# A change to a kernel

A Trainium2 kernel in raw Bass. Each change is traced through the code before it is run; then its result is given, and at the end why.

## The inputs

From the reference program:

~~~python
kernel_name = 'mk_seq_preln_d4_jaxref_r8_87b3b8'
~~~

The reference program's inputs, by name, type and shape:

~~~text
L0_attn_x: float32 [1, 2048, 128]
L0_attn_Wq: float32 [128, 128]
L0_attn_bq: float32 [128]
L0_attn_Wk: float32 [128, 128]
L0_attn_bk: float32 [128]
L0_attn_Wv: float32 [128, 128]
L0_attn_bv: float32 [128]
L0_attn_Wo: float32 [128, 128]
L0_attn_bo: float32 [128]
L0_ffn_W1: float32 [512, 128]
L0_ffn_W2: float32 [128, 512]
L0_ffn_ln_g: float32 [128]
L0_ffn_ln_b: float32 [128]
L0_ffn_router_W: float32 [64, 128]
L0_ffn_router_b: float32 [64]
L0_ffn_raw_U: float32 [64, 128]
L0_ffn_raw_V: float32 [64, 128]
L0_ffn_gamma: float32 [1, 1, 128]
L1_attn_Wq: float32 [128, 128]
L1_attn_bq: float32 [128]
L1_attn_Wk: float32 [128, 128]
L1_attn_bk: float32 [128]
L1_attn_Wv: float32 [128, 128]
L1_attn_bv: float32 [128]
L1_attn_Wo: float32 [128, 128]
L1_attn_bo: float32 [128]
L1_ffn_w1: float32 [128, 512]
L1_ffn_b1: float32 [512]
L1_ffn_w2: float32 [512, 128]
L1_ffn_b2: float32 [128]
L2_attn_Wq: float32 [128, 1024]
L2_attn_Wk: float32 [128, 256]
L2_attn_Wv: float32 [128, 256]
L2_attn_Wo: float32 [1024, 128]
L2_ffn_gate_w: float32 [128, 8]
L2_ffn_w1: float32 [8, 128, 512]
L2_ffn_b1: float32 [8, 512]
L2_ffn_w2: float32 [8, 512, 128]
L2_ffn_b2: float32 [8, 128]
L2_ffn_gamma: float32 [128]
L2_ffn_beta: float32 [128]
L3_attn_w_att_val: float32 [16, 8, 8]
L3_attn_wv_w: float32 [128, 128]
L3_attn_wv_b: float32 [128]
L3_attn_out_w: float32 [128, 128]
L3_attn_out_b: float32 [128]
L3_ffn_norm_scale: float32 [128]
L3_ffn_gate_w: float32 [128, 8]
L3_ffn_gate_b: float32 [8]
L3_ffn_mlp1_w: float32 [8, 128, 512]
L3_ffn_mlp1_b: float32 [8, 512]
L3_ffn_mlp2_w: float32 [8, 256, 128]
L3_ffn_mlp2_b: float32 [8, 128]
~~~

## The kernel

This version passes the check below. Parts that the changes do not touch are left out, as marked.

~~~python
from contextlib import ExitStack
import numpy as np
import concourse.bass as bass
from concourse import mybir
ALU = mybir.AluOpType
ACT = mybir.ActivationFunctionType
AX = mybir.AxisListType
F32 = mybir.dt.float32
BF16 = mybir.dt.bfloat16
F16 = mybir.dt.float16
P = 128
S = 2048
H = 16
CW = 512
CH = S // CW
# ... lines 16 to 21 left out
ONE_PAIR = float(np.array([0x3F803F80], np.uint32).view(np.float32)[0])
# ... lines 23 to 27 left out
    def sem(n):
        taken.append(nc.alloc_semaphore(f"{name}_{n}"))
        return taken[-1]
# ... lines 31 to 35 left out
class Shape:
    def __init__(self, wide, scale, ident, group, blocks, dtype, v_cols, v_dims, order, max_row0, max_scale,
                 max_banks, out_bank0, out_banks, o_rows, q_loads, k_loads):
        self.wide = wide
        self.scale = scale
        self.ident = ident
        self.group = group
        self.groups = H // group
# ... lines 44 to 56 left out
def attention_core(nc, psum, cfg, q_ring, k_res, xn, w_v, v_width, v_all, load_k, load_q, store_o, name):
    with ExitStack() as ctx:
        def sb(n, shape, dt):
            return ctx.enter_context(nc.sbuf_tensor(f"{name}_{n}", shape, dt))
        sem = stage_semaphores(nc, ctx, name)
# ... lines 62 to 77 left out
        k_loaded = [sem(f"k_loaded{g}") for g in range(cfg.groups)]
# ... lines 79 to 105 left out
        PER = P // cfg.v_cols
# ... lines 107 to 115 left out
        def _(pe):
# ... lines 117 to 146 left out
            def pv(h, kt, first):
# ... lines 148 to 151 left out
                for c in range(first, first + PER):
                    at = cfg.v_cols * (c % PER)
                    mm = nc.tensor.matmul(psum[at:at + cfg.v_cols, cfg.out_bank0 + c // PER, :], v_head[:, kt, :],
# ... lines 155 to 157 left out
            def sum_up(h, last=False):
                pe.wait_ge(dve_added, (h + 1) * (2 * (TT - 1)))
                pe.wait_ge(pool_added, (h + 1) * (2 * (TT - 1)))
                pe.wait_ge(max_copied, H if last else h + 2)
# ... lines 162 to 165 left out
            def head(h, ahead, first=False):
# ... lines 167 to 204 left out
            for g in range(1, cfg.groups):
# ... lines 206 to 210 left out
            head(0, 2, first=True)
            with pe.Fori(1, H - 2) as h:
                head(h, 2)
            head(H - 2, 1)
            head(H - 1, 0)
            for first in range(0, CH, PER):
                pv(H - 1, TT - 1, first)
            if cfg.wide:
                sum_up(H - 1, last=True)
        @block.scalar
        def _(act):
            for t in range(TT):
                act.wait_ge(v_ready, t + 1)
                nc.scalar.copy(v_all[:, t, :], psum[:, V_BANKS[t % 2], 0:v_width]).then_inc(v_copied, 1)
            def head(h):
                for kt in range(TT):
                    for c in range(CH):
# ... lines 228 to 234 left out
                        nc.scalar.activation(probs[:, CH * (kt % 2) + c, :], psum[:, c, :], ACT.Exp,
                                             scale=cfg.scale).then_inc(exp_done, 1)
            head(0)
            with act.Fori(1, H) as h:
                head(h)
# ... lines 240 to 249 left out
        def _(dve):
# ... lines 251 to 276 left out
            def head(h, ahead, first=False):
# ... lines 278 to 303 left out
            head(0, 2, first=True)
            with dve.Fori(1, H - 2) as h:
                head(h, 2)
            head(H - 2, 1)
            head(H - 1, 0)
            if cfg.wide:
                for c in range(2):
                    add_up(dve, nc.vector, H - 1, TT - 1, c, dve_added)
            copy_out(H - 1)
            if cfg.wide:
                copy_sum(H - 1)
        @block.gpsimd
        def _(pool):
# ... lines 317 to 329 left out
            def split_max(hm):
# ... lines 331 to 333 left out
                nc.gpsimd.tensor_tensor(max_parts[:, 0, :], max_row[:, :], scale_row[:, :],
                                        ALU.mult).then_inc(split_step, 1)
                nc.gpsimd.tensor_tensor(max_rest[:, :], max_row[:, :], scale_row[:, :],
                                        ALU.mult).then_inc(split_step, 1)
                pool.wait_ge(split_step, k + 2)
                nc.gpsimd.tensor_tensor(max_rest2[:, :], max_rest[:, :], max_parts[:, 0, :],
                                        ALU.subtract).then_inc(split_step, 1)
                pool.wait_ge(split_step, k + 3)
                nc.gpsimd.tensor_tensor(max_parts[:, 1, :], max_rest[:, :], max_parts[:, 0, :],
                                        ALU.subtract).then_inc(split_step, 1)
                pool.wait_ge(split_step, k + 4)
                nc.gpsimd.tensor_tensor(max_parts[:, 2, :], max_rest2[:, :], max_parts[:, 1, :],
                                        ALU.subtract).then_inc(split_step, 1)
# ... lines 347 to 350 left out
            def head(h, ahead):
# ... lines 352 to 360 left out
            head(0, 1)
            with pool.Fori(1, H - 1) as h:
                head(h, 1)
            head(H - 1, 0)
        @block.sync
        def _(sp):
            def put_max_rows(hm):
                sp.wait_ge(split_step, (hm + 1) * 5)
                for j in range(3):
                    dst = q_ring[cfg.max_row0 + j:cfg.max_row0 + j + 1,
                                 bass.ds((hm % 4) * (cfg.blocks * S) + (cfg.blocks - 1) * S, S)]
                    sp.dma_start(dst, max_parts[:, j, :]).then_inc(max_rows_in, 16)
# ... lines 373 to 388 left out
            for g in range(2, cfg.groups):
# ... lines 390 to 394 left out
            with sp.Fori(1, H - 3) as h:
# ... lines 396 to 398 left out
            for h in range(H - 3, H - 1):
                put_out(h - 1)
                put_max_rows(h + 1)
            put_out(H - 2)
            put_out(H - 1)
            sp.wait_ge(out_stored, H * 16 * CH)
            if cfg.wide:
                sp.wait_ge(sum_stored, H * 16)
def attend(nc, psum, ident, xn, w_v, v_width, v_all, q_ring, k_res, q_dram, k_dram, o_dram, wide, scale, name):
    if wide:
        order = [("max", 0), ("score", 0), ("score", 1), ("max", 1), ("score", 2), ("score", 3), ("max", 2),
                 ("pv", 0), ("max", 3), ("pv", 2)]
        cfg = Shape(wide=True, scale=scale, ident=ident, group=4, blocks=2, dtype=F16, v_cols=64, v_dims=64,
                    order=order, max_row0=64, max_scale=1.0 / MAX_UNIT, max_banks=(4, 7, 4, 7), out_bank0=5,
                    out_banks=2, o_rows=64, q_loads=3, k_loads=3)
        def load_q(sp, h, loaded):
            at = (h % 4) * (2 * S)
            rows = bass.ds(h * 64, 64)
            sp.dma_start(q_ring[:, bass.ds(at, S)], q_dram[:, rows, :]).then_inc(loaded, 16)
            sp.dma_start(q_ring[0:64, bass.ds(at + S, S)], q_dram[0:1, rows, :]).then_inc(loaded, 16)
            sp.dma_start(q_ring[64:67, bass.ds(at + S, S)], q_ring[96:99, bass.ds(at + S, S)]).then_inc(loaded, 16)
        def load_k(sp, g, loaded):
            at = g * 2 * S
            rows = slice(g * 64, g * 64 + 64)
            sp.dma_start(k_res[0:64, at:at + S], k_dram[0, rows, :]).then_inc(loaded, 16)
            sp.dma_start(k_res[64:128, at:at + S], k_dram[0, rows, :]).then_inc(loaded, 16)
            sp.dma_start(k_res[0:64, at + S:at + 2 * S], k_dram[1, rows, :]).then_inc(loaded, 16)
        def store_o(sp, h, c, src):
            if c is None:
                return sp.dma_start(o_dram[bass.ds(h, 1), 64, :], src)
            return sp.dma_start(o_dram[bass.ds(h, 1), 0:64, c * CW:(c + 1) * CW], src)
    else:
        order = [("max", 0), ("score", 0), ("score", 1), ("max", 1), ("score", 2), ("score", 3), ("max", 2),
                 ("max", 3), ("pv", 0)]
        cfg = Shape(wide=False, scale=scale, ident=ident, group=1, blocks=1, dtype=BF16, v_cols=32, v_dims=8,
                    order=order, max_row0=48, max_scale=1.0, max_banks=(4, 5, 4, 7), out_bank0=6,
                    out_banks=1, o_rows=9, q_loads=4, k_loads=3)
        def load_q(sp, h, loaded):
            at = (h % 4) * S
            rows = bass.ds(h * 8, 8)
            for part, n, r in ((0, 3, 0), (1, 2, 24), (2, 1, 40)):
                sp.dma_start(q_ring[r:r + 8 * n, bass.ds(at, S)],
                             q_dram[part:part + 1, rows, :].broadcast_to([n, 8, S])).then_inc(loaded, 16)
            sp.dma_start(q_ring[48:51, bass.ds(at, S)], q_ring[64:67, bass.ds(at, S)]).then_inc(loaded, 16)
        def load_k(sp, h, loaded):
            rows = slice(h * 8, h * 8 + 8)
            for n, r in ((3, 0), (2, 24), (1, 40)):
                sp.dma_start(k_res[r:r + 8 * n, h * S:(h + 1) * S],
                             k_dram[0:n, rows, :]).then_inc(loaded, 16)
        def store_o(sp, h, c, src):
            return sp.dma_start(o_dram[bass.ds(h, 1), :, c * CW:(c + 1) * CW], src)
    attention_core(nc, psum, cfg, q_ring, k_res, xn, w_v, v_width, v_all, load_k, load_q, store_o, name)
def normalise(nc, psum, name, src, dst, mean_w, pick, eps, centre=True, gain=None, shift=None):
    with ExitStack() as ctx:
        def sb(n, shape, dt=F32):
            return ctx.enter_context(nc.sbuf_tensor(f"{name}_{n}", shape, dt))
        sem = stage_semaphores(nc, ctx, name)
        centred = sb("centred", [P, S]) if centre else src
        squares = sb("squares", [P, S])
        spread = sb("spread", [P, CW])
        scale = sb("scale", [P, CW])
        eps_col = sb("eps_col", [P, 1])
        affine = sb("affine", [P, 2])
        affine_in = sem("affine_in")
        eps_set = sem("eps_set")
        mean_ready = sem("mean_ready")
        centred_ready = sem("centred_ready")
        squares_ready = sem("squares_ready")
        var_ready = sem("var_ready")
        spread_ready = sem("spread_ready")
        scale_ready = sem("scale_ready")
# ... lines 470 to 475 stand in the diff
        @block.sync
        def _(sp):
            if gain is not None:
                sp.dma_start(affine[:, 0:1], gain).then_inc(affine_in, 16)
                if shift is not None:
                    sp.dma_start(affine[:, 1:2], shift).then_inc(affine_in, 16)
        @block.tensor
        def _(pe):
            if centre:
                for c in range(CH):
                    nc.tensor.matmul(psum[:, c, :], mean_w[:, :], part(src, c), start=True,
                                     stop=True).then_inc(mean_ready, 1)
            for c in range(CH):
# ... lines 489 to 500 stand in the diff
                if centre:
                    act.wait_ge(centred_ready, c + 1)
                nc.scalar.activation(part(squares, c), part(centred, c), ACT.Square).then_inc(squares_ready, 1)
            act.wait_ge(eps_set, 1)
            act.wait_ge(var_ready, CH)
            nc.scalar.activation(spread[:, :], psum[:, VAR_BANK, :], ACT.Sqrt,
                                 bias=eps_col[:, :]).then_inc(spread_ready, 1)
        @block.vector
        def _(dve):
            nc.vector.memset(eps_col[:, :], eps).then_inc(eps_set, 1)
            if centre:
                for c in range(CH):
                    dve.wait_ge(mean_ready, c + 1)
# ... lines 514 to 535 stand in the diff
    q_half = q_ring.shape[1] // 2
    engine.memset(q_ring[:, n * q_half:(n + 1) * q_half].bitcast(F32), 0.0).then_inc(done, 1)
    eng.wait_ge(done, 1)
    if wide:
        for i, at in enumerate(range(n * half + S, (n + 1) * half, 2 * S)):
            engine.memset(k_res[64:P, at:at + S], MAX_UNIT).then_inc(done, 1)
            eng.wait_ge(done, i + 2)
    else:
        engine.memset(k_res[:, n * half:(n + 1) * half].bitcast(F32), ONE_PAIR).then_inc(done, 1)
def project(nc, psum, name, xn, jobs, w_loads, rope, w_v, w_v_dram, rings=None, mean_w=None, exp_scale=None,
            q_jobs=0):
    J = len(jobs)
    narrow = exp_scale is None
    R = 5 if J % 5 == 0 else 4
    n_parts = 3 if narrow else 2
    LOW_LAG = 2
    with ExitStack() as ctx:
        def sb(n, shape, dt=F32):
            return ctx.enter_context(nc.sbuf_tensor(f"{name}_{n}", shape, dt))
        sem = stage_semaphores(nc, ctx, name)
        w = sb("w", [P, J, P])
        b = sb("b", [P, J])
        w_in = sem("w_in")
        if rope is not None:
            w_turned = sb("w_turned", [P, J, P])
            b_turned = sb("b_turned", [P, J])
            cos = sb("cos", [P, S])
            sin = sb("sin", [P, S])
            by_cos = sb("by_cos", [P, R, CW])
            by_sin = sb("by_sin", [P, R, CW])
        value = sb("value", [P, R, CW])
        if narrow:
            rest = sb("rest", [P, R, CW])
        else:
            squares = sb("squares", [P, J, P])
            bound = sb("bound", [P, 2])
            power = sb("power", [P, 2])
            inverse = sb("inverse", [P, 2])
            unit = sb("unit", [P, 2])
            factor = sb("factor", [P, 2])
            both = sb("both", [P, 1])
# ... lines 577 to 580 left out
        parts = sb("parts", [P, R, n_parts, CW], BF16 if narrow else F16)
# ... lines 582 to 585 left out
        rest_ready = sem("rest_ready")
# ... lines 587 to 619 left out
        if rope is not None:
            loads += [(w_turned[:, first:first + n, :], turned) for first, n, src, turned in w_loads]
        if narrow:
            loads += [(b[:, j:j + 1], jobs[j][0]) for j in range(J)]
            if rope is not None:
                loads += [(b_turned[:, j:j + 1], jobs[j][1]) for j in range(J)]
        @block.sync
        def _(sp):
            for dst, src in loads:
                sp.dma_start(dst, src).then_inc(w_in, 16)
            if rope is not None:
# ... lines 631 to 634 left out
            def store(c, n):
                sp.wait_ge(low_ready, count(c, n + 1))
                sp.dma_start(jobs[n % J][2][:, :, bass.ds(c * CW, CW)].rearrange("n p w -> p n w"),
                             parts[:, slot(c, n), :, :]).then_inc(stored[slot(c, n)], 16)
# ... lines 639 to 642 left out
        def _(pe):
            pe.wait_ge(w_in, 16 * len(loads))
# ... lines 645 to 652 left out
            def matmul(c, n):
                after(pe, turned_done if rope is not None else value_ready, count(c, n - 1))
                x_c = xn[:, bass.ds(c * CW, CW)]
                mm = nc.tensor.matmul(psum[:, n % 2, :], w[:, n, :], x_c, start=True, stop=True)
                if rope is not None:
                    mm = nc.tensor.matmul(psum[:, 2 + n % 2, :], w_turned[:, n, :], x_c, start=True, stop=True)
                mm.then_inc(proj_ready, 1)
            over_values(pe, [(matmul, 0)])
        @block.scalar
        def _(act):
            act.wait_ge(w_in, 16 * len(loads))
            if not narrow:
                nc.scalar.activation(squares[:, :, :], w[:, :, :], ACT.Square).then_inc(squares_ready, 1)
                act.wait_ge(step, 2)
                nc.scalar.activation(bound[:, :], bound[:, :], ACT.Sqrt, scale=2.0 * P * P).then_inc(root_ready, 1)
# ... lines 668 to 672 left out
            def high(c, n):
                act.wait_ge(value_ready, count(c, n + 1))
                after(act, stored[slot(c, n)], turns(c, n) * 16)
                nc.scalar.copy(parts[:, slot(c, n), 0, :], value[:, slot(c, n), :]).then_inc(high_ready, 1)
            def mid(c, n):
                act.wait_ge(rest_ready, count(c, n + 1))
                nc.scalar.copy(parts[:, slot(c, n), 1, :], rest[:, slot(c, n), :]).then_inc(mid_ready, 1)
            over_values(act, ([(biased, 0)] if rope is None else []) + [(high, 0)] + ([(mid, 1)] if narrow else []))
        @block.vector
        def _(dve):
            if rings is not None:
                preset(dve, nc.vector, *rings, not narrow, 0, dve_set)
            if not narrow:
# ... lines 686 to 695 left out
                link(nc.vector.tensor_scalar(inverse[:, :], bound[:, :], 1e-15, None, ALU.max))
                link(nc.vector.reciprocal(power[:, :], inverse[:, :]))
                link(nc.vector.tensor_scalar(unit[:, :].bitcast(mybir.dt.uint32), power[:, :].bitcast(mybir.dt.uint32),
                                             0x7F800000, None, ALU.bitwise_and))
                link(nc.vector.tensor_scalar(factor[:, :], unit[:, :], QK_BOUND, None, ALU.mult))
                link(nc.vector.tensor_tensor(both[:, :], factor[:, 0:1], factor[:, 1:2], ALU.mult))
                link(nc.vector.reciprocal(exp_scale[:, :], both[:, :]))
                link(nc.vector.tensor_scalar(exp_scale[:, :], exp_scale[:, :], 0.125, None, ALU.mult))
                for t in (w, w_turned):
                    for k, at in ((0, slice(0, q_jobs)), (1, slice(q_jobs, J))):
                        nc.vector.tensor_scalar(t[:, at, :], t[:, at, :], factor[:, k:k + 1], None,
                                                ALU.mult).then_inc(weights_ready, 1)
            dve.wait_ge(w_in, 16 * len(loads))
            if rope is not None:
                dve.wait_ge(tables_in, 32)
            def turn(c, n):
                dve.wait_ge(proj_ready, count(c, n + 1))
                after(dve, value_ready, count(c, n - R + 1))
                at = bass.ds(c * CW, CW)
                for dst, bank, bias, table in ((by_cos, n % 2, b, cos), (by_sin, 2 + n % 2, b_turned, sin)):
                    if narrow:
                        ins = nc.vector.scalar_tensor_tensor(dst[:, slot(c, n), :], psum[:, bank, :],
                                                             bias[:, n:n + 1], table[:, at], ALU.add, ALU.mult)
                    else:
                        ins = nc.vector.tensor_tensor(dst[:, slot(c, n), :], psum[:, bank, :], table[:, at], ALU.mult)
                ins.then_inc(turned_done, 1)
            def low(c, n):
                k = slot(c, n)
                if narrow:
                    dve.wait_ge(mid_ready, count(c, n + 1))
                    nc.vector.tensor_tensor(parts[:, k, 2, :], rest[:, k, :], parts[:, k, 1, :],
                                            ALU.subtract).then_inc(low_ready, 1)
                else:
                    dve.wait_ge(high_ready, count(c, n + 1))
                    nc.vector.tensor_tensor(parts[:, k, 1, :], value[:, k, :], parts[:, k, 0, :],
                                            ALU.subtract).then_inc(low_ready, 1)
            over_values(dve, [(turn, 0), (low, LOW_LAG)] if rope is not None else [(low, 0)])
        @block.gpsimd
        def _(pool):
            if rings is not None:
                preset(pool, nc.gpsimd, *rings, not narrow, 1, pool_set)
            def add(c, n):
                pool.wait_ge(turned_done, count(c, n + 1))
                after(pool, low_ready, count(c, n - R + 1))
                nc.gpsimd.tensor_tensor(value[:, slot(c, n), :], by_cos[:, slot(c, n), :], by_sin[:, slot(c, n), :],
                                        ALU.add).then_inc(value_ready, 1)
            def subtract(c, n):
                pool.wait_ge(high_ready, count(c, n + 1))
                nc.gpsimd.tensor_tensor(rest[:, slot(c, n), :], value[:, slot(c, n), :], parts[:, slot(c, n), 0, :],
                                        ALU.subtract).then_inc(rest_ready, 1)
            steps = [(add, 0)] if rope is not None else []
            if narrow:
                steps.append((subtract, 1))
            over_values(pool, steps)
def project_out(nc, psum, name, o_dram, d, w_dram, b_dram, b_v_dram, spread_dram, x):
    groups = H * d // P
    per = P // d
    SPLIT = P // H
    with ExitStack() as ctx:
        def sb(n, shape, dt=F32):
            return ctx.enter_context(nc.sbuf_tensor(f"{name}_{n}", shape, dt))
        sem = stage_semaphores(nc, ctx, name)
        w = sb("w", [P, groups, P])
# ... lines 759 to 768 stand in the diff
        consts_in = sem("consts_in")
        w_in = sem("w_in")
        o_in = [sem(f"o_in{g}") for g in range(groups)]
# ... lines 772 to 777 stand in the diff
        bias_ready = sem("bias_ready")
        b_ready = sem("b_ready")
        x_ready = sem("x_ready")
        n_loads = 1 if b_dram is None else 3
        block = ctx.enter_context(nc.Block())
        @block.sync
        def _(sp):
            sp.dma_start(sums[:, :], o_dram[:, d, :].rearrange("h (a t) -> h a t", a=SPLIT)).then_inc(sums_in, 16)
            sp.dma_start(w[:, :, :], w_dram).then_inc(consts_in, 16)
# ... lines 787 to 793 stand in the diff
        def _(pool):
# ... lines 795 to 812 stand in the diff
                after(pe, o_ready, n - 1)
                nc.tensor.matmul(psum[:, n % 2, :], spread[:, g * P:(g + 1) * P],
                                 inverse_row[:, c * CW:(c + 1) * CW], start=True, stop=True).then_inc(spread_ready, 1)
            def out(n):
                c, g = units[n]
                pe.wait_ge(o_ready, n + 1)
                nc.tensor.matmul(psum[:, CH + c, :], w[:, g, :], o_unit[:, n % 2, :],
                                 start=g == 0, stop=g == groups - 1).then_inc(y_part, 1)
            spread_sums(0)
            for n in range(len(units)):
                if n + 1 < len(units):
                    spread_sums(n + 1)
                out(n)
        @block.vector
# ... lines 827 to 832 stand in the diff
                dve.wait_ge(bias_ready, 1)
                dve.wait_ge(consts_in, 16 * n_loads)
                nc.vector.tensor_tensor(b_all[:, :], psum[:, 3, 0:1], b[:, :], ALU.add).then_inc(b_ready, 1)
            n = 0
            for c in range(CH):
                for g in range(groups):
                    dve.wait_ge(o_in[g], 16)
                    dve.wait_ge(spread_ready, n + 1)
                    after(dve, y_part, n - 1)
                    nc.vector.tensor_tensor(o_unit[:, n % 2, :], o[:, g, c * CW:(c + 1) * CW], psum[:, n % 2, :],
                                            ALU.mult).then_inc(o_ready, 1)
                    n += 1
            dve.wait_ge(b_ready, 1)
            for c in range(CH):
                dve.wait_ge(y_part, groups * (c + 1))
                at = slice(c * CW, (c + 1) * CW)
                nc.vector.scalar_tensor_tensor(x[:, at], psum[:, CH + c, :], b_all[:, 0:1], x[:, at],
                                               ALU.add, ALU.add).then_inc(x_ready, 1)
def mlp(nc, psum, name, xn, w1_dram, b1_dram, w2_dram, b2_dram, x):
    HB = 4
    with ExitStack() as ctx:
        def sb(n, shape, dt=F32):
            return ctx.enter_context(nc.sbuf_tensor(f"{name}_{n}", shape, dt))
        sem = stage_semaphores(nc, ctx, name)
        w1 = sb("w1", [P, HB * P])
        w2 = sb("w2", [P, HB, P])
        b1 = sb("b1", [P, HB])
        b2 = sb("b2", [P, 1])
        hidden = sb("hidden", [P, HB, CW])
        w_in = sem("w_in")
        b_clear = sem("b_clear")
        h_ready = sem("h_ready")
        h_done = sem("h_done")
        y_ready = sem("y_ready")
        y_part = sem("y_part")
        x_ready = sem("x_ready")
        loads = [(w1[:, :], w1_dram), (w2[:, :, :], w2_dram)]
        if b1_dram is not None:
# ... lines 871 to 873 left out
        def _(sp):
            for dst, src in loads:
                sp.dma_start(dst, src).then_inc(w_in, 16)
        @block.tensor
        def _(pe):
            pe.wait_ge(w_in, 16 * len(loads))
# ... lines 880 to 893 left out
        def _(act):
            act.wait_ge(w_in, 16 * len(loads))
            if b1_dram is None:
# ... lines 897 to 906 left out
        def _(dve):
            dve.wait_ge(w_in, 16 * len(loads))
            if b1_dram is None:
# ... lines 910 to 912 left out
            for c in range(CH):
                dve.wait_ge(y_part, HB * (c + 1))
                at = slice(c * CW, (c + 1) * CW)
                nc.vector.scalar_tensor_tensor(x[:, at], psum[:, CH + c, :], b2[:, 0:1], x[:, at],
                                               ALU.add, ALU.add).then_inc(x_ready, 1)
def route(nc, psum, name, t, w_dram, b_dram, E, gates_t, ident, kind):
    with ExitStack() as ctx:
        def sb(n, shape, dt=F32):
            return ctx.enter_context(nc.sbuf_tensor(f"{name}_{n}", shape, dt))
        sem = stage_semaphores(nc, ctx, name)
# ... lines 923 to 936 left out
        w_in = sem("w_in")
# ... lines 938 to 946 left out
        n_loads = 1 + (b_dram is not None)
        block = ctx.enter_context(nc.Block())
        @block.sync
        def _(sp):
            sp.dma_start(w[:, :], w_dram).then_inc(w_in, 16)
            if b_dram is not None:
                sp.dma_start(b[:, :], b_dram.partition_broadcast(P)).then_inc(w_in, 16)
# ... lines 954 to 958 left out
        def _(pe):
            pe.wait_ge(w_in, 16 * n_loads)
# ... lines 961 to 969 left out
        def _(dve):
# ... lines 971 to 975 left out
            dve.wait_ge(w_in, 16 * n_loads)
            for i in range(TT):
                dve.wait_ge(logit_ready, i + 1)
                if b_dram is None:
# ... lines 980 to 985 left out
            if kind == "latent":
                link(nc.vector.tensor_scalar(t1[:, :, :], logits[:, :, :], 10.0, -10.0, ALU.min, ALU.max))
                link(nc.vector.tensor_scalar(t2[:, :, :], t1[:, :, :], -1.0, None, ALU.mult))
# ... lines 989 to 993 left out
                link(nc.vector.reciprocal(gates[:, :, :], logits[:, :, :]))
                link(nc.vector.tensor_tensor(logits[:, :, :], t2[:, :, :], gates[:, :, :], ALU.mult))
                dve.wait_ge(act_out, 2)
                link(nc.vector.tensor_tensor(t2[:, :, :], logits[:, :, :], t3[:, :, :], ALU.mult))
# ... lines 998 to 1006 left out
                link(nc.vector.tensor_tensor(t2[:, :, :], t1[:, :, :], t3[:, :, :], ALU.mult))
# ... lines 1008 to 1010 left out
                link(nc.vector.reciprocal(col3[:, :], col2[:, :]))
                dve.wait_ge(act_out, 3)
                link(nc.vector.tensor_tensor(col2[:, :], col3[:, :], index_f[:, :, 0], ALU.mult))
                nc.vector.tensor_tensor(gates[:, :, :], t2[:, :, :],
                                        col2[:, :].unsqueeze(2).broadcast_to(full), ALU.mult).then_inc(gates_ready, 1)
            else:
                link(nc.vector.tensor_reduce(col[:, :], logits[:, :, :], AX.X, ALU.max))
                nc.vector.tensor_tensor(t1[:, :, :], logits[:, :, :], col[:, :].unsqueeze(2).broadcast_to(full),
                                        ALU.subtract).then_inc(act_in, 1)
                dve.wait_ge(act_out, 1)
                chosen = logits
                if kind == "probs":
                    link(nc.vector.tensor_reduce(col2[:, :], t2[:, :, :], AX.X, ALU.add))
                    link(nc.vector.reciprocal(col3[:, :], col2[:, :]))
                    link(nc.vector.tensor_tensor(t3[:, :, :], t2[:, :, :],
                                                 col3[:, :].unsqueeze(2).broadcast_to(full), ALU.mult))
# ... lines 1027 to 1041 left out
                link(nc.vector.tensor_tensor(t1[:, :, :], logits[:, :, :], t2[:, :, :], ALU.mult))
                link(nc.vector.tensor_reduce(col2[:, :], t1[:, :, :], AX.X, ALU.add))
                link(nc.vector.reciprocal(col3[:, :], col2[:, :]))
                nc.vector.tensor_tensor(gates[:, :, :], t1[:, :, :],
                                        col3[:, :].unsqueeze(2).broadcast_to(full), ALU.mult).then_inc(gates_ready, 1)
# ... lines 1047 to 1061 left out
def latent(nc, psum, name, xn, u_t_dram, u_dram, v_dram, gamma_dram, gates_t, x):
    E = 64
    with ExitStack() as ctx:
        def sb(n, shape, dt=F32):
            return ctx.enter_context(nc.sbuf_tensor(f"{name}_{n}", shape, dt))
        sem = stage_semaphores(nc, ctx, name)
# ... lines 1068 to 1072 left out
        inverse = sb("inverse", [E, 2])
        both = sb("both", [E, 1])
        gamma = sb("gamma", [P, 1])
        mixed = sb("mixed", [E, CH, CW])
        w_in = sem("w_in")
# ... lines 1078 to 1086 left out
        def _(sp):
            for dst, src in ((u_t[:, :], u_t_dram), (uv[:, 0, :], u_dram), (uv[:, 1, :], v_dram),
                             (gamma[:, :], gamma_dram)):
                sp.dma_start(dst, src).then_inc(w_in, 16)
        @block.tensor
        def _(pe):
            pe.wait_ge(w_in, 64)
# ... lines 1094 to 1105 left out
        def _(dve):
# ... lines 1107 to 1111 left out
            dve.wait_ge(w_in, 64)
            link(nc.vector.tensor_tensor(squares[:, :, :], uv[:, :, :], uv[:, :, :], ALU.mult))
# ... lines 1114 to 1116 left out
            link(nc.vector.reciprocal(inverse[:, :], length[:, :]))
            link(nc.vector.tensor_tensor(both[:, :], inverse[:, 0:1], inverse[:, 1:2], ALU.mult))
            for c in range(CH):
                dve.wait_ge(h_ready, c + 1)
                nc.vector.scalar_tensor_tensor(mixed[:, c, :], psum[0:E, c, :], both[:, 0:1],
                                               gates_t[0:E, c * CW:(c + 1) * CW], ALU.mult,
                                               ALU.mult).then_inc(mixed_ready, 1)
            for c in range(CH):
                dve.wait_ge(y_ready, c + 1)
                at = slice(c * CW, (c + 1) * CW)
                nc.vector.scalar_tensor_tensor(x[:, at], psum[:, CH + c, :], gamma[:, 0:1], x[:, at],
                                               ALU.mult, ALU.add).then_inc(x_ready, 1)
def experts(nc, psum, name, t, residual, gates_t, gates_dram, w1_dram, b1_dram, w2_dram, b2_dram, x, kind):
    E, HB = 8, 4
    OB = 4 if kind == "gelu" else 2
    with ExitStack() as ctx:
        def sb(n, shape, dt=F32):
            return ctx.enter_context(nc.sbuf_tensor(f"{name}_{n}", shape, dt))
        sem = stage_semaphores(nc, ctx, name)
# ... lines 1136 to 1148 left out
        w_in = [sem(f"w_in{e}") for e in range(E)]
# ... lines 1150 to 1175 left out
        def _(sp):
# ... lines 1177 to 1179 left out
            for e in range(E):
                sp.dma_start(w1[:, e, :], w1_dram[:, e, :]).then_inc(w_in[e], 16)
                sp.dma_start(w2[:, e, :, :], w2_dram[:, e, :, :]).then_inc(w_in[e], 16)
# ... lines 1183 to 1190 left out
        def _(pe):
# ... lines 1192 to 1198 left out
            def chunk(c):
# ... lines 1200 to 1203 left out
                for e in range(E):
                    pe.wait_ge(w_in[e], 32)
# ... lines 1206 to 1220 left out
        def _(act):
            act.wait_ge(b_in, 32)
            def gate_half(c, k):
                act.wait_ge(glu_ready, c * NY + (k + 1))
                after(act, h_done, c * NY + (k - 3))
                nc.scalar.activation(sig[:, k % 4, :], glu[:, k % 4, :], ACT.Sigmoid,
                                     scale=1.702).then_inc(sig_ready, 1)
            def chunk(c):
                for e in range(E):
# ... lines 1230 to 1236 left out
                    else:
                        for j in range(2):
# ... lines 1239 to 1241 left out
                            for i, dst in ((0, glu), (1, lin)):
                                b = e * HB + 2 * i + j
                                act.wait_ge(h_ready, c * NH + (2 * k + i + 1))
                                nc.scalar.activation(dst[:, k % 4, :], psum[:, (2 * k + i) % 4, :], ACT.Identity,
# ... lines 1246 to 1252 left out
        def _(dve):
            dve.wait_ge(b_in, 32)
            def take(c, e):
# ... lines 1256 to 1258 left out
                nc.vector.tensor_tensor(gated[:, e % 2, :], psum[:, 4 + e % 2, :], gate[:, e, :],
                                        ALU.mult).then_inc(y_taken, 1)
            def chunk(c):
                at = bass.ds(c * CW, CW)
                dve.wait_ge(bias_ready, c + 1)
                after(dve, total_step, c * E)
                nc.vector.tensor_tensor(extra[:, :], psum[:, 6, :], residual[:, at],
                                        ALU.add).then_inc(extra_ready, 1)
                for e in range(E):
                    if kind == "swiglu":
                        for j in range(2):
# ... lines 1270 to 1279 left out
                            nc.vector.scalar_tensor_tensor(prod[:, k % 4, :], lin[:, k % 4, :], 1.0,
                                                           glu[:, k % 4, :], ALU.add, ALU.mult
# ... lines 1282 to 1288 left out
        def _(pool):
# ... lines 1290 to 1300 left out
            def chunk(c):
                for e in range(E):
                    if kind == "swiglu":
                        for j in range(2):
# ... lines 1305 to 1308 left out
                            nc.gpsimd.tensor_tensor(hidden[:, k % 4, :], prod[:, k % 4, :], sig[:, k % 4, :],
                                                    ALU.mult).then_inc(h_done, 1)
# ... lines 1311 to 1314 left out
                at = bass.ds(c * CW, CW)
                pool.wait_ge(total_step, (c + 1) * E)
                nc.gpsimd.tensor_tensor(x[:, at], x[:, at], total[:, :], ALU.add).then_inc(x_ready, 1)
            over_chunks(pool, chunk)
def block_stack(nc, a, out):
    with ExitStack() as ctx:
        psum = ctx.enter_context(nc.psum_tensor("psum", [P, 8, CW], F32))
# ... lines 1322 to 1325 left out
        pick = ctx.enter_context(nc.sbuf_tensor("pick", [P, CH * P], F32))
# ... lines 1327 to 1331 left out
        def narrow_attention(n, jobs, w_loads, rope, q_ring, k_res, q_dram, k_dram, rings=None):
            o_dram = dram(f"o{n}", (H, 9, S))
            with nc.sbuf_tensor(f"v_all{n}", [P, TT, P], F32) as v_all, \
                    nc.sbuf_tensor(f"w_v{n}", [P, P], F32) as w_v:
# ... lines 1336 to 1338 left out
            project_out(nc, psum, f"out{n}", o_dram, 8, a[f"l{n}_wo"], a[f"l{n}_bo"], a[f"l{n}_bv"],
                        a["spread_narrow"], x)
        with nc.sbuf_tensor("q_ring", [P, 4 * S], BF16) as q_ring, nc.sbuf_tensor("k_res", [P, H * S], BF16) as k_res:
            with nc.Block() as block:
                @block.sync
                def _(sp):
                    for c in range(CH):
                        at = slice(c * CW, (c + 1) * CW)
                        sp.dma_start(x[:, at], a["x_t"][:, at]).then_inc(loaded, 16)
                    sp.dma_start(ident[:, :], a["identity"]).then_inc(loaded, 16)
                    sp.dma_start(pick[:, :], a["pick"]).then_inc(loaded, 16)
# ... lines 1350 to 1357 left out
            normalise(nc, psum, "norm0a", x, xn, mean_w, pick, 1e-5)
# ... lines 1359 to 1361 left out
            normalise(nc, psum, "norm0f", x, xn, mean_w, pick, 1e-5)
            with nc.sbuf_tensor("gates0", [64, S], F32) as gates_t:
                with nc.sbuf_tensor("router_in0", [P, S], F32) as router_in:
                    normalise(nc, psum, "norm0r", xn, router_in, mean_w, pick, 1e-5, gain=a["l0_ln_g"],
# ... lines 1366 to 1370 left out
            normalise(nc, psum, "norm1a", x, xn, mean_w, pick, 1e-5)
# ... lines 1372 to 1375 left out
            normalise(nc, psum, "norm1f", x, xn, mean_w, pick, 1e-5)
            mlp(nc, psum, "mlp1", xn, a["l1_w1"], a["l1_b1"], a["l1_w2"], a["l1_b2"], x)
        normalise(nc, psum, "norm2a", x, xn, mean_w, pick, 1e-5)
        q, k, o = dram("q2", (2, 8 * P, S), F16), dram("k2", (2, 2 * P, S), F16), dram("o2", (H, 65, S))
# ... lines 1380 to 1382 left out
        with nc.sbuf_tensor("v_all2", [P, TT, 2 * P], F32) as v_all, \
                nc.sbuf_tensor("w_v2", [P, 2 * P], F32) as w_v, nc.sbuf_tensor("exp_scale", [P, 1], F32) as exp_scale, \
                nc.sbuf_tensor("q_ring2", [P, 4 * 2 * S], F16) as q_ring, \
                nc.sbuf_tensor("k_res2", [P, 4 * 2 * S], F16) as k_res:
# ... lines 1387 to 1389 left out
        project_out(nc, psum, "out2", o, 64, a["l2_wo"], None, None, a["spread_wide"], x)
        normalise(nc, psum, "norm2f", x, xn, mean_w, pick, 1e-5)
        with nc.sbuf_tensor("gates2", [8, S], F32) as gates_t, nc.sbuf_tensor("expert_in2", [P, S], F32) as t:
            normalise(nc, psum, "norm2e", xn, t, mean_w, pick, 1e-5, gain=a["l2_gamma"], shift=a["l2_beta"])
            route(nc, psum, "route2", t, a["l2_gate"], None, 8, gates_t, ident, "probs")
            experts(nc, psum, "moe2", t, xn, gates_t, dram("gates2_dram", (8, S)), a["l2_w1"], a["l2_b1"], a["l2_w2"],
                    a["l2_b2"], x, "gelu")
        with nc.sbuf_tensor("q_ring3", [P, 4 * S], BF16) as q_ring, nc.sbuf_tensor("k_res3", [P, H * S], BF16) as k_res:
            normalise(nc, psum, "norm3a", x, xn, mean_w, pick, 1e-5)
            q, k = dram("q3", (3, P, S), BF16), dram("k3", (3, P, S), BF16)
            narrow_attention(3, [(a["zero_col"], None, q), (a["zero_col"], None, k)],
                             [(0, 1, a["l3_wq"], None), (1, 1, a["identity"], None)], None, q_ring, k_res, q, k,
                             (q_ring, k_res))
        normalise(nc, psum, "norm3f", x, xn, mean_w, pick, 1e-5)
        with nc.sbuf_tensor("gates3", [8, S], F32) as gates_t, nc.sbuf_tensor("expert_in3", [P, S], F32) as t:
            normalise(nc, psum, "norm3e", xn, t, mean_w, pick, 1e-5, centre=False, gain=a["l3_norm"])
            route(nc, psum, "route3", t, a["l3_gate"], a["l3_gate_b"], 8, gates_t, ident, "logits")
            experts(nc, psum, "moe3", t, xn, gates_t, dram("gates3_dram", (8, S)), a["l3_w1"], a["l3_b1"], a["l3_w2"],
                    a["l3_b2"], x, "swiglu")
        stored = ctx.enter_context(nc.semaphore("stored"))
        with nc.Block() as block:
            @block.sync
            def _(sp):
                sp.dma_start(out, x[:, :]).then_inc(stored, 16)
                sp.wait_ge(stored, 16)
def rope_tables(dim, rows, turn):
    inv = (1.0 / 10000.0 ** (np.arange(0, dim, 2, dtype=np.float32) / np.float32(dim))).astype(np.float32)
    angle = np.outer(inv, np.arange(S, dtype=np.float32)).astype(np.float32)
    d = np.arange(rows) % dim
    sign = np.where(turn(d), np.float32(-1), np.float32(1))[:, None]
    angle = angle[d % (dim // 2)]
    return np.cos(angle).astype(np.float32), (np.sin(angle) * sign).astype(np.float32)
def layout(i):
    def rows(w):
        return np.ascontiguousarray(w)
    def col(b):
        return rows(np.reshape(b, (P, 1)))
    a = {"x_t": rows(i["L0_attn_x"][0].T), "identity": np.eye(P, dtype=np.float32),
# ... lines 1428 to 1435 stand in the diff
            a[f"l{n}_b{s}"] = col(i[f"L{n}_attn_b{s}"])
    a["l0_w1"] = rows(i["L0_ffn_W1"].T)
    a["l0_w2"] = rows(i["L0_ffn_W2"].T.reshape(4, P, P).transpose(1, 0, 2))
    a["l0_ln_g"], a["l0_ln_b"] = col(i["L0_ffn_ln_g"]), col(i["L0_ffn_ln_b"])
    a["l0_router"], a["l0_router_b"] = rows(i["L0_ffn_router_W"].T), i["L0_ffn_router_b"]
    a["l0_u_t"], a["l0_u"], a["l0_v"] = rows(i["L0_ffn_raw_U"].T), i["L0_ffn_raw_U"], i["L0_ffn_raw_V"]
    a["l0_gamma"] = col(i["L0_ffn_gamma"])
    pair = np.arange(P) ^ 1
    for s in "qk":
        a[f"l1_w{s}_turned"] = rows(i[f"L1_attn_W{s}"][pair].T)
        a[f"l1_b{s}_turned"] = col(i[f"L1_attn_b{s}"][pair])
    a["l1_cos"], a["l1_sin"] = rope_tables(8, P, lambda d: d % 2 == 0)
    a["l1_w1"] = i["L1_ffn_w1"]
    a["l1_b1"] = rows(i["L1_ffn_b1"].reshape(4, P).T)
    a["l1_w2"] = rows(i["L1_ffn_w2"].reshape(4, P, P).transpose(1, 0, 2))
    a["l1_b2"] = col(i["L1_ffn_b2"])
    for s in "qkv":
        a[f"l2_w{s}"] = i[f"L2_attn_W{s}"]
    for s, n in (("q", 1024), ("k", 256)):
        a[f"l2_w{s}_turned"] = rows(i[f"L2_attn_W{s}"][:, np.arange(n) ^ 32])
    a["l2_cos"], a["l2_sin"] = rope_tables(64, P, lambda d: d < 32)
    a["l2_wo"] = rows(i["L2_attn_Wo"].reshape(8, P, P).transpose(1, 0, 2))
    a["l2_gamma"], a["l2_beta"], a["l2_gate"] = col(i["L2_ffn_gamma"]), col(i["L2_ffn_beta"]), i["L2_ffn_gate_w"]
    a["l2_w1"] = rows(i["L2_ffn_w1"].transpose(1, 0, 2))
    a["l2_b1"] = rows(i["L2_ffn_b1"].reshape(8, 4, P).transpose(2, 0, 1).reshape(P, 32))
    a["l2_w2"] = rows(i["L2_ffn_w2"].reshape(8, 4, P, P).transpose(2, 0, 1, 3))
    a["l2_b2"] = i["L2_ffn_b2"]
    wq = np.zeros((P, P), np.float32)
    for n in range(H):
        wq[8 * n:8 * n + 8, 8 * n:8 * n + 8] = i["L3_attn_w_att_val"][n]
    a["l3_wq"] = wq
    a["l3_wv"], a["l3_bv"] = rows(i["L3_attn_wv_w"].T), col(i["L3_attn_wv_b"])
    a["l3_wo"], a["l3_bo"] = rows(i["L3_attn_out_w"].T), col(i["L3_attn_out_b"])
    a["l3_norm"], a["l3_gate"], a["l3_gate_b"] = col(i["L3_ffn_norm_scale"]), i["L3_ffn_gate_w"], i["L3_ffn_gate_b"]
    halves = np.concatenate([np.arange(0, 512, 2), np.arange(1, 512, 2)])
    a["l3_w1"] = rows(i["L3_ffn_mlp1_w"][:, :, halves].transpose(1, 0, 2))
# ... lines 1472 to 1475 left out
def kernel(**inputs):
# ... lines 1477 to 1480 left out
    for name, value in layout({k: np.asarray(v) for k, v in inputs.items()}).items():
        value = np.ascontiguousarray(value)
# ... lines 1483 to 1488 left out
    return np.ascontiguousarray(r.results[0]["out_y_t"].T)[None]
~~~

## The check

Each version is built for the chip and then run in the instruction-level simulator with its race detector on. The run must end, and the outputs must be finite and agree with the reference within bounds. A version can fail by a data race, a semaphore race, a deadlock, NaN or inf, wrong values, a read of memory that it has not written, or a refusal by the build. The simulator fills memory that was never written with NaN and refuses most reads of bytes that still belong to an earlier tile. The race detector takes semaphore waits and drains, with what follows from them, as order. Queue order serves between TensorE's matmuls and transposes, except in the row-tile case below; on another engine it does not order a compute instruction's write after an earlier compute instruction's read, whatever the distance. It also counts as data races, when nothing orders them, two engines on one PSUM bank and 32-partition quadrant, reads included; two matmuls from different row tiles of one tiling mode into one bank and quadrant; and two Pool instructions in which different Q7 cores both read or both write the same 16 partitions, the cores being counted from each operand's start partition. A wait on an engine's compute instruction covers its earlier compute instructions. Most reads of SBUF or PSUM bytes last written under another tensor's name are refused, padding included.

## Change 1, to the kernel above

~~~diff
--- before.py
+++ after.py
@@ -470,6 +470,8 @@
         picked = sem("picked")
         unit_ready = sem("unit_ready")
         VAR_BANK = CH
+        def half(k):
+            return slice(k * CW // 2, (k + 1) * CW // 2)
         block = ctx.enter_context(nc.Block())
         def part(t, c):
             return t[:, c * CW:(c + 1) * CW]
@@ -489,12 +491,13 @@
                 pe.wait_ge(squares_ready, c + 1)
                 nc.tensor.matmul(psum[32 * c:32 * c + 32, VAR_BANK, :], mean_w[:, 0:32], part(squares, c),
                                  start=True, stop=True).then_inc(var_ready, 1)
-            pe.wait_ge(scale_ready, 1)
-            for c in range(CH):
-                if centre:
-                    pe.wait_ge(centred_ready, c + 1)
-                nc.tensor.matmul(psum[:, c, :], pick[:, c * P:(c + 1) * P], scale[:, :], start=True,
-                                 stop=True).then_inc(picked, 1)
+            if centre:
+                pe.wait_ge(centred_ready, CH)
+            for k in range(2):
+                pe.wait_ge(scale_ready, k + 1)
+                for c in range(CH):
+                    nc.tensor.matmul(psum[:, k * CH + c, 0:CW // 2], pick[:, c * P:(c + 1) * P],
+                                     scale[:, half(k)], start=True, stop=True).then_inc(picked, 1)
         @block.scalar
         def _(act):
             for c in range(CH):
@@ -514,22 +517,26 @@
                     nc.vector.tensor_tensor(part(centred, c), part(src, c), psum[:, c, :],
                                             ALU.subtract).then_inc(centred_ready, 1)
             dve.wait_ge(spread_ready, 1)
-            nc.vector.reciprocal(scale[:, :], spread[:, :]).then_inc(scale_ready, 1)
+            for k in range(2):
+                nc.vector.reciprocal(scale[:, half(k)], spread[:, half(k)]).then_inc(scale_ready, 1)
             if gain is not None:
                 dve.wait_ge(affine_in, 16 if shift is None else 32)
             if centre:
                 dve.wait_ge(centred_ready, CH)
-            for c in range(CH):
-                dve.wait_ge(picked, c + 1)
-                if gain is None:
-                    nc.vector.tensor_tensor(part(dst, c), part(centred, c), psum[:, c, :],
-                                            ALU.mult).then_inc(unit_ready, 1)
-                else:
-                    nc.vector.scalar_tensor_tensor(part(dst, c), part(centred, c), affine[:, 0:1], psum[:, c, :],
-                                                   ALU.mult, ALU.mult).then_inc(unit_ready, 1)
+            for k in range(2):
+                for c in range(CH):
+                    at = slice(c * CW + half(k).start, c * CW + half(k).stop)
+                    dve.wait_ge(picked, k * CH + (c + 1))
+                    if gain is None:
+                        nc.vector.tensor_tensor(dst[:, at], centred[:, at], psum[:, k * CH + c, 0:CW // 2],
+                                                ALU.mult).then_inc(unit_ready, 1)
+                    else:
+                        nc.vector.scalar_tensor_tensor(dst[:, at], centred[:, at], affine[:, 0:1],
+                                                       psum[:, k * CH + c, 0:CW // 2], ALU.mult, ALU.mult
+                                                       ).then_inc(unit_ready, 1)
             if shift is not None:
                 for c in range(CH):
-                    dve.wait_ge(unit_ready, c + 1)
+                    dve.wait_ge(unit_ready, CH + c + 1)
                     nc.vector.tensor_scalar(part(dst, c), part(dst, c), affine[:, 1:2], None, ALU.add)
 def preset(eng, engine, q_ring, k_res, wide, n, done):
     half = k_res.shape[1] // 2
@@ -759,10 +766,13 @@
         b = sb("b", [P, 1])
         b_v = sb("b_v", [P, 1])
         b_all = sb("b_all", [P, 1])
-        spread = sb("spread", [P, groups * P])
+        spread_f = sb("spread_f", [P, groups * P])
+        spread = sb("spread", [P, groups * P], BF16)
         sums = sb("sums", [P, S // SPLIT])
         inverse = sb("inverse", [P, S // SPLIT])
-        inverse_row = sb("inverse_row", [P, S])
+        rest = sb("rest", [P, 2, S // SPLIT])
+        parts = sb("parts", [P, 3, S // SPLIT], BF16)
+        inverse_row = sb("inverse_row", [P, S], BF16)
         o = sb("o", [P, groups, S])
         o_unit = sb("o_unit", [P, 2, CW])
         sums_in = sem("sums_in")
@@ -772,6 +782,9 @@
         rows_clear = sem("rows_clear")
         inverse_ready = sem("inverse_ready")
         inverse_in = sem("inverse_in")
+        part_ready = sem("part_ready")
+        rest_ready = sem("rest_ready")
+        spread_set = sem("spread_set")
         spread_ready = sem("spread_ready")
         o_ready = sem("o_ready")
         y_part = sem("y_part")
@@ -787,7 +800,7 @@
             if b_dram is not None:
                 sp.dma_start(b[:, :], b_dram).then_inc(consts_in, 16)
                 sp.dma_start(b_v[:, :], b_v_dram).then_inc(consts_in, 16)
-            sp.dma_start(spread[:, :], spread_dram).then_inc(w_in, 16)
+            sp.dma_start(spread_f[:, :], spread_dram).then_inc(w_in, 16)
             for g in range(groups):
                 sp.dma_start(o[:, g, :], o_dram[g * per:(g + 1) * per, 0:d, :]).then_inc(o_in[g], 16)
         @block.gpsimd
@@ -795,18 +808,20 @@
             nc.gpsimd.memset(inverse_row[:, :], 0.0).then_inc(rows_clear, 1)
         @block.scalar
         def _(act):
+            act.wait_ge(w_in, 16)
+            nc.scalar.copy(spread[:, :], spread_f[:, :]).then_inc(spread_set, 1)
             act.wait_ge(rows_clear, 1)
-            act.wait_ge(inverse_ready, 1)
-            act.dma_start(inverse_row[0:H, :].rearrange("h (a t) -> h a t", a=SPLIT),
-                          inverse[:, :]).then_inc(inverse_in, 16)
+            for k in range(3):
+                act.wait_ge(part_ready, k + 1)
+                act.dma_start(inverse_row[k * H:(k + 1) * H, :].rearrange("h (a t) -> h a t", a=SPLIT),
+                              parts[:, k, :]).then_inc(inverse_in, 16)
         @block.tensor
         def _(pe):
             pe.wait_ge(consts_in, 16 * n_loads)
             if b_dram is not None:
                 nc.tensor.matmul(psum[:, 3, 0:1], w[:, 0, :], b_v[:, :], start=True, stop=True).then_inc(bias_ready, 1)
-            pe.wait_ge(w_in, 16)
-            pe.wait_ge(rows_clear, 1)
-            pe.wait_ge(inverse_in, 16)
+            pe.wait_ge(spread_set, 1)
+            pe.wait_ge(inverse_in, 48)
             units = [(c, g) for c in range(CH) for g in range(groups)]
             def spread_sums(n):
                 c, g = units[n]
@@ -827,6 +842,15 @@
         def _(dve):
             dve.wait_ge(sums_in, 16)
             nc.vector.reciprocal(inverse[:, :], sums[:, :]).then_inc(inverse_ready, 1)
+            dve.wait_ge(inverse_ready, 1)
+            nc.vector.tensor_copy(parts[:, 0, :], inverse[:, :]).then_inc(part_ready, 1)
+            left = inverse[:, :]
+            for k in range(2):
+                dve.wait_ge(part_ready, k + 1)
+                nc.vector.tensor_tensor(rest[:, k, :], left, parts[:, k, :], ALU.subtract).then_inc(rest_ready, 1)
+                left = rest[:, k, :]
+                dve.wait_ge(rest_ready, k + 1)
+                nc.vector.tensor_copy(parts[:, k + 1, :], left).then_inc(part_ready, 1)
             if b_dram is None:
                 nc.vector.memset(b_all[:, :], 0.0).then_inc(b_ready, 1)
             else:
@@ -1428,8 +1452,9 @@
          "zero_col": np.zeros((P, 1), np.float32)}
     h = np.arange(P)[:, None]
     a["pick"] = np.repeat(h == 32 * np.arange(CH)[None, :], P, axis=1).astype(np.float32)
-    a["spread_narrow"] = (np.arange(P)[None, :] // 8 == h).astype(np.float32)
-    a["spread_wide"] = (np.arange(8 * P)[None, :] // 64 == h).astype(np.float32)
+    head = np.where(h < 3 * H, h % H, -1)
+    a["spread_narrow"] = (np.arange(P)[None, :] // 8 == head).astype(np.float32)
+    a["spread_wide"] = (np.arange(8 * P)[None, :] // 64 == head).astype(np.float32)
     for n in (0, 1):
         for s in "qkvo":
             a[f"l{n}_w{s}"] = rows(i[f"L{n}_attn_W{s}"].T)
~~~

### Trace

1. The diff, hunk by hunk.
- `normalise`: helper `half(k)`, columns 0:256 or 256:512.
- PE: one `centred_ready >= CH` wait; eight `pick` matmuls into `psum[:, k*CH+c, 0:256]`, banks 0 to 7, gated by `scale_ready >= k+1`.
- DVE: two reciprocals, eight half products, shift pass waits `unit_ready >= CH+c+1`.
- `project_out`: new `spread_f` (F32), `rest`, `parts` (BF16); `spread` and `inverse_row` become BF16.
- New semaphores `part_ready`, `rest_ready`, `spread_set`.
- SP loads `spread_f`.
- ACT casts into `spread` and issues three DMAs on `inverse_in`; PE drops the `w_in` and `rows_clear` waits, waits `spread_set >= 1` and `inverse_in >= 48`.
- DVE splits `inverse` into three bf16 parts.
- `layout`: rows 0 to 47 of the spread tables map to head `h % 16`.

2. Bank 4 in `normalise`. CH = 4, so `VAR_BANK` = 4, and trip k=1, c=0 writes bank 4. Can it overwrite the variance while ACT reads it? The Sqrt reads `psum[:, VAR_BANK, :]` and increments `spread_ready`. DVE waits `spread_ready >= 1`, then issues the reciprocals; PE waits `scale_ready >= 2` before k=1. The Sqrt is complete through that chain. The variance matmuls are earlier on the PE queue and were already awaited by ACT at `var_ready >= CH`.

3. Banks 0 to 3. The mean in bank c is read by the DVE subtract that increments `centred_ready`. `pe.wait_ge(centred_ready, CH)` stands before every `pick` matmul and covers all four reads. With `centre=False` no earlier instruction of this function reads those banks.

4. Collisions between PE writes and DVE reads. Matmul number j = k*4+c writes bank j and brings `picked` to j+1. DVE reads bank j after `picked >= j+1`: trip (0,0) waits 1 for bank 0, (0,3) waits 4 for bank 3, (1,0) waits 5 for bank 4, (1,3) waits 8 for bank 7. Each bank has one `pick` write, so later PE work is always in another bank. Banks 5 to 7 are new to this function. The other stages use them too (`psum[:, CH + c, :]`), each stage in its own `nc.Block()`, the same boundary that hands over `x` and banks 0 to 4; the body of `stage_semaphores` is left out.

5. `scale`. Reciprocal k writes `scale[:, half(k)]`. PE at k=0 reads columns 0:256 after `scale_ready >= 1`, while the second reciprocal writes columns 256:512, disjoint bytes. One engine increments the semaphore in order, so values 1 and 2 each have a single source. Shapes: stationary [128,128], moving [128,256], output [128,256] fp32, half a bank, `start=True`.

6. Values. The variance of chunk c sits in partitions 32c to 32c+31, column j for token c*512+j. `pick[:, c*P:(c+1)*P]` selects row 32c, so bank k*4+c column j holds the scale of token c*512 + 256k + j. `at` runs from c*512+256k for 256 columns: (0,0) gives 0:256, (1,0) gives 256:512, (1,3) gives 1792:2048. The indices agree and all 2048 columns of `dst` are written. Columns 256:512 of these banks are not read by the products.

7. Shift pass. Chunk c needs product c+1 and product 4+c+1. The wait for `CH + c + 1` (5 for c=0, 8 for c=3) covers both, as a wait covers earlier instructions. The maximum, 8, is reached. `centred` is read after `dve.wait_ge(centred_ready, CH)`. No cycle arises: `scale_ready` reaches 2 before DVE first waits on `picked`.

8. DVE split chain. SPLIT = 8, so tiles are [128,256]. The copy into `parts[:,0]` follows `inverse_ready >= 1`; `part_ready` = 1. Trip k=0: wait 1, `rest[:,0] = inverse - parts[:,0]`, `rest_ready` = 1, wait 1, copy into `parts[:,1]`, `part_ready` = 2. Trip k=1: wait 2, `rest[:,1] = rest[:,0] - parts[:,1]`, where the earlier `rest_ready >= 1` wait covers `rest[:,0]`; wait 2, copy into `parts[:,2]`, `part_ready` = 3. Every slice is written once and before its read. Both SBUF inputs start at partition 0. VectorE computes in fp32, so an fp32 and a bf16 input are converted on read; three 8-bit significands recover about 24 bits.

9. The three DMAs. DMA k waits `part_ready >= k+1`, reads `parts[:, k, :]` (128×256 bf16, 512 B runs) and writes partitions 0:16, 16:32, 32:48 of `inverse_row`, 16×2048 elements, equal counts. Source and destination are both BF16, so no cast is asked of the ACT queue; the Trainium skill, "DMA: Bandwidth & Descriptors", ties casts to GpSimd. The destination takes partitions from dim 0, and `a` steps 256 elements inside the row. `act.wait_ge(rows_clear, 1)` precedes all three, ordering them after the memset. The destinations are disjoint.

10. Is `inverse_in` a semaphore race? That page warns that partial counts of DMAs sharing a semaphore prove nothing. The only wait is 48, the total of three increments of 16, which needs all three landed.

11. Removed PE waits. `w_in`: PE no longer reads the DMA target; ACT waits `w_in >= 16`, copies `spread_f` to `spread`, and PE waits `spread_set >= 1`. `rows_clear`: the memset precedes the ACT wait, which precedes the DMAs, whose completion PE awaits at 48. Rows 48 to 127 are thus zero and written under the name `inverse_row`. The ACT wait on `inverse_ready` is replaced by the `part_ready` chain. None of these waits depends on PE, so no cycle forms; the bias matmul still comes before them.

12. `spread_sums`. Both operands are now BF16, output fp32 in bank n%2. Column m of group g has ones in rows h, h+16, h+32 for head (g*128+m)//d; `head` is -1 for rows 48 up and matches no column. The 0/1 entries are exact in bf16, and the sum of three parts is formed in fp32, as the Trainium skill, "TensorE: Matmul & The Clock Gate", gives for accumulation. Narrow: groups = 1, table [128,128]. Wide: groups = 8, table [128,1024]. Both match `spread_f`. The waits of `spread_sums` and `out` are untouched.

13. Space, bytes per partition. Narrow: old 512 + 8192 = 8704; new 512 + 256 + 2048 + 1536 + 4096 = 8448. Wide: old 4096 + 8192 = 12288; new 4096 + 2048 + 2048 + 1536 + 4096 = 13824, a growth of 1.5 KiB after the rings of layer 2 are freed. Three more semaphores per `project_out` stage; the total held cannot be formed from the printed lines.

14. Weighing. No fault was found in steps 2 to 13. The riskiest new access is the k=1, c=0 matmul into bank 4, closed by `pe.wait_ge(scale_ready, k + 1)` through `dve.wait_ge(spread_ready, 1)`. Next is the read of `inverse_row` rows 48 up, closed by `act.wait_ge(rows_clear, 1)` and `pe.wait_ge(inverse_in, 48)`. The remaining risk lies in left-out lines and in builder checks on the bf16 operands. The version is expected to pass.

Verdict before the run: it passes the check (chance of passing: 88 in 100).

### Result

The version passed the check.

## Why change 1 passed

A near version failed with a data race:

~~~text
PsumBankConflict: PSUM bank conflict (core 0): PE WRITE(psum) and the earlier DVE READ(psum) both use PSUM bank 0, partitions 0-31, and nothing orders them: the earlier instruction is DVE instruction #11 and engine PE is only synchronized with DVE instructions through #10.
Prior Instruction I-141 : DVE TensorTensor wait:S[norm0a_picked]>=1 out=[dt.float32@xn_set:[[2048, 128], [1, 256]]] in=[dt.float32@norm0a_centred_set:[[2048, 128], [1, 256]], dt.float32@psum_set:[[4096, 128], [1, 256]]] op=AluOpType.mult  update:S[norm0a_unit_ready]++1
[cut]
~~~

From that version to this one:

~~~diff
--- before.py
+++ after.py
@@ -497,6 +497,6 @@
                 pe.wait_ge(scale_ready, k + 1)
                 for c in range(CH):
-                    nc.tensor.matmul(psum[:, c, half(k)], pick[:, c * P:(c + 1) * P], scale[:, half(k)],
-                                     start=True, stop=True).then_inc(picked, 1)
+                    nc.tensor.matmul(psum[:, k * CH + c, 0:CW // 2], pick[:, c * P:(c + 1) * P],
+                                     scale[:, half(k)], start=True, stop=True).then_inc(picked, 1)
         @block.scalar
         def _(act):
@@ -529,9 +529,9 @@
                     dve.wait_ge(picked, k * CH + (c + 1))
                     if gain is None:
-                        nc.vector.tensor_tensor(dst[:, at], centred[:, at], psum[:, c, half(k)],
+                        nc.vector.tensor_tensor(dst[:, at], centred[:, at], psum[:, k * CH + c, 0:CW // 2],
                                                 ALU.mult).then_inc(unit_ready, 1)
                     else:
                         nc.vector.scalar_tensor_tensor(dst[:, at], centred[:, at], affine[:, 0:1],
-                                                       psum[:, c, half(k)], ALU.mult, ALU.mult
+                                                       psum[:, k * CH + c, 0:CW // 2], ALU.mult, ALU.mult
                                                        ).then_inc(unit_ready, 1)
             if shift is not None:
~~~

The weakest place was the PSUM target of the split `pick` matmuls in `normalise`. Nothing holds PE's k=1 matmuls behind DVE's k=0 products: after the variance matmuls PE waits only on `centred_ready` and `scale_ready`, and both reciprocals come before the products. The line `psum[:, k * CH + c, 0:CW // 2]` keeps this safe. With CH = 4 the eight matmuls go to banks 0 to 7, one each, and DVE reads bank j only after `picked >= j+1`.

The near version wrote `psum[:, c, half(k)]`, putting both halves in bank c. Its message names I-141, the product waiting `norm0a_picked>=1`, reading bank 0. It is DVE instruction #11, after one memset, four subtracts, two reciprocals and other instructions, while PE is synchronized only through #10. The PE write is not named; it is likely k=1, c=0, columns 256:512 of bank 0.

The columns are disjoint, but the rule goes by bank and 32-partition quadrant. The message states it, and the Trainium skill, "PSUM — Partial Sum Buffer", agrees: a different address in the same bank and quadrant still collides.

The new layout reuses bank 4, `VAR_BANK`. `pe.wait_ge(scale_ready, k + 1)` follows `dve.wait_ge(spread_ready, 1)`, so the Sqrt read has finished. Behaviour on the chip: not run.

The trace in hindsight. Step 4 decided it: one `pick` write per bank, so later PE work never shares a bank with a pending DVE read. Step 2 closed the reuse of bank 4.

Step 4 rested on the left-out body of `stage_semaphores` and the block boundary for banks 5 to 7. Step 13 could not total the semaphores, and its "after the rings of layer 2 are freed" holds for the wide call. The pass settles those doubts for the checker, along with step 14's doubt on builder checks of the bf16 operands and step 8's estimate of the three-part accuracy on these inputs.

To carry over. When a matmul-then-read stage is split into column halves, check that each half has its own PSUM bank or that the later matmul and the earlier half's reader are ordered, since disjoint columns in one bank and quadrant still conflict. Then check each newly used bank for an earlier reader and the wait chain that covers it.
